# A change to a kernel

A Trainium2 kernel in raw Bass. Each change is traced through the code before it is run; then its result is given, and at the end why.

## The kernel

This version passes the check below. Parts that the changes do not touch are left out, as marked.

~~~python
from contextlib import ExitStack
import concourse.bass as bass
from concourse import mybir
P = 128
F32 = mybir.dt.float32
F32R = mybir.dt.float32r
I32 = mybir.dt.int32
U32 = mybir.dt.uint32
ALU = mybir.AluOpType
ACT = mybir.ActivationFunctionType
CH = 256
BATCH = 64
CUTS = (0, 4, 7, 10, 13)
XPOS = 1
PACE = 0.9
XPOS = 1
PACE = 0.9
AHEAD = 8
def dlrm(nc, x, cat, emb, bw, bb, tw, tb, out):
    S, ND = x.shape
    T, V, E = emb.shape
    F = T + 1
    NCH, NB = S // CH, S // BATCH
    G = CH // 4
    GPB = BATCH * T // P
    STEPS = CH // 16
    NI = S * T // P
    IR = NI // 4
    D0, D1, D2 = (w.shape[1] for w in bw)
    H0, H1, H2, H3, _ = (w.shape[1] for w in tw)
    KX = tw[0].shape[0]
    XK = [min(P, KX - k * P) for k in range((KX + P - 1) // P)]
    assert E == P and D2 == P and GPB == CUTS[-1] and GPB * P == BATCH * T
    assert (26 * IR) % 26 == 0 and (P * IR) % T == 0
    with ExitStack() as ctx:
        def sb(name, shape, dt=F32):
            return ctx.enter_context(nc.sbuf_tensor(name, shape, dt))
        def psum(name, shape):
            return ctx.enter_context(nc.psum_tensor(name, shape, F32))
        def sem(name):
            return ctx.enter_context(nc.semaphore(name))
        unit = 512
        NU = (4 * H0 + 8 * H1 + 8 * H2 + 4 * H3) // unit
        w_hi = sb("w_hi", [P, NU * unit], F32R)
        w_lo = sb("w_lo", [P, NU * unit], F32R)
        w_last = sb("w_last", [P, 2])
        base = [0, 4 * H0, 4 * H0 + 8 * H1, 4 * H0 + 8 * H1 + 8 * H2]
        b_bot = sb("b_bot", [P, (D0 + D1 + D2) // P])
        b_top = sb("b_top", [P, (H0 + H1 + H2 + H3) // P])
        b_last = sb("b_last", [1, 1])
        ident = sb("ident", [P, P])
# ... lines 52 to 55 left out
        bottom = sb("bottom", [P, S])
        rows = sb("rows", [P, GPB, E])
        feat = sb("feat", [P, BATCH, 32])
        gram = sb("gram", [P, F, G])
        xin = sb("xin", [P, 2, 4, CH], F32R)
        act_f = sb("act_f", [P, 2, CH])
        stage = sb("stage", [P, 2, unit])
        ybuf = sb("ybuf", [1, CH])
        arena = sb("arena", [P, 6144], F32R)
        h0 = arena[:, 0:4096].rearrange("p (a t n) -> p a t n", a=2, t=8)
        h1 = arena[:, 4096:6144].rearrange("p (a t n) -> p a t n", a=2, t=4)
        h2 = h0[:, :, 4:8]
        h3 = stage[:, 0, :].rearrange("p (t n) -> p t n", t=2)
        wb0 = arena[:, 0:512]
        wb1 = arena[:, 512:2560].rearrange("p (a k n) -> p a k n", a=2, k=4)
        wb2 = arena[:, 2560:3072].rearrange("p (a k n) -> p a k n", a=2, k=2)
        x1 = arena[:, 3072:5120].rearrange("p (a t n) -> p a t n", a=2, t=4)
        x2 = arena[:, 5120:6144].rearrange("p (a t n) -> p a t n", a=2, t=2)
        xT = xin[:].rearrange("p a k n -> p (a k n)")
        rows_flat = rows[:].rearrange("p i e -> p (i e)")
        cat_i = rows_flat[0:IR, 0:512].bitcast(I32)
        cat_f = rows_flat[0:IR, 512:1024]
        cat_w = rows_flat[0:IR, 1024:1536]
        gram_flat = gram[:].rearrange("p f g -> p (f g)")
        raw1 = gram_flat[:, 0:4 * D1]
        raw2 = gram_flat[:, 4 * D1:4 * D1 + 2 * D2]
        raw0 = act_f[:].rearrange("p a n -> p (a n)")
        x_raw = gram_flat[:, 1280:1280 + 16 * ND].rearrange("p (b d) -> p b d", d=ND)
        x_rep = bottom[:].rearrange("p (b q r) -> p b q r", b=16, q=4)
        Z = nc.dram_tensor("gram_scratch", (P, F, G), F32, kind="Internal").ap()
        Zv = Z.rearrange("(j m) f g -> m f j g", j=4)
        ps_t = psum("ps_t", [P, 2, 512])
        ps_g = psum("ps_g", [P, 2, 512])
        ps_m = psum("ps_m", [P, 2, 512])
        ps_a = psum("ps_a", [P, 2, 512])
        const_done = sem("const_done")
        zero_done = sem("zero_done")
        cat_in = sem("cat_in")
        x_loaded = sem("x_loaded")
        wb_in = sem("wb_in")
# ... lines 96 to 99 left out
        idx_ready = sem("idx_ready")
        idx_copied = sem("idx_copied")
        steps_begun = sem("steps_begun")
        x_turned = sem("x_turned")
        xT_step = sem("xT_step")
        wb_step = sem("wb_step")
        stage_in = [sem(f"stage_in{i}") for i in range(2)]
        w_split = sem("w_split")
        w_high = sem("w_high")
        gathered = [sem(f"gathered{i}") for i in range(4)]
# ... lines 110 to 113 left out
        z_written = sem("z_written")
        pairs_in = [sem(f"pairs_in{i}") for i in range(3)]
        x_high = sem("x_high")
        x_ready = sem("x_ready")
        bot_mm = sem("bot_mm")
        bot_ev = sem("bot_ev")
        bot_high = sem("bot_high")
        bot_split = sem("bot_split")
        mlp_mm = sem("mlp_mm")
        mlp_ev = sem("mlp_ev")
        h_high = sem("h_high")
        h_split = sem("h_split")
        l2_step = sem("l2_step")
        y_out = sem("y_out")
        PRE = 3
        OUTS = ([("L0", m) for m in range(PRE, 8)] + [("L1", m) for m in range(8)] +
                [("L2", m) for m in range(4)] + [("N0", m) for m in range(PRE)] +
                [("L3", m) for m in range(2)] + [("L4", 0)])
        NO = len(OUTS)
        SPLIT = [o for o in OUTS if o[0] in ("L0", "L1", "L2", "N0")]
        NS = len(SPLIT)
        MM = [o for o in OUTS if o[0] in ("L0", "L1", "N0", "L3")]
        NM = len(MM)
        assert NS % 2 == 0 and NM % 2 == 0
        def out_no(c, o):
            return PRE + c * NO + OUTS.index(o) + 1
        def split_no(c, o):
            return PRE + c * NS + SPLIT.index(o) + 1
        def half(o, of):
            return (PRE + of.index(o)) % 2
# ... lines 144 to 165 left out
        ORDER = body_order()
        LEFT = STEPS - AHEAD
        def body_items(last, preps):
            for o in ORDER:
                if last and o[0] in ("N0", "X"):
                    continue
                if o[0] == "prep" and o[1] > preps:
                    continue
                yield o
        READS = []
        row = 0
        for m in range(T):
            f = m + 1
# ... lines 179 to 187 left out
        def jg(ap):
            return ap.rearrange("p (g j) -> p j g", j=4)
        @block.sync
        def _(sp):
            sp.dma_start(cat_i, cat.rearrange("s t -> (s t)").rearrange("(b a q) -> a b q", a=IR, q=P))\
                .then_inc(cat_in, 16)
            sp.wait_ge(zero_done, 1)
            sp.dma_start(x_raw, x.rearrange("(p b) d -> p b d", b=16)).then_inc(x_loaded, 16)
            for q in range(4):
                sp.dma_start(raw0[32 * q:32 * q + 16, :], bw[0]).then_inc(wb_in, 16)
            sp.dma_start(raw1.rearrange("p (k n) -> p k n", k=4), bw[1].rearrange("(k p) n -> p k n", p=P))\
                .then_inc(wb_in, 16)
            sp.dma_start(raw2.rearrange("p (k n) -> p k n", k=2), bw[2].rearrange("(k p) n -> p k n", p=P))\
                .then_inc(wb_in, 16)
            ctx.enter_context(nc.allow_non_contiguous_dma(reason="biases and last weights, once"))
            col = 0
            for b in bb:
                n = b.shape[0] // P
                sp.dma_start(b_bot[:, col:col + n], b.rearrange("(k p) -> p k", p=P)).then_inc(bias_in, 16)
                col += n
            col = 0
            for b in tb[:4]:
                n = b.shape[0] // P
                sp.dma_start(b_top[:, col:col + n], b.rearrange("(k p) -> p k", p=P)).then_inc(bias_in, 16)
                col += n
            sp.dma_start(b_last[:], tb[4].rearrange("(a b) -> a b", a=1)).then_inc(bias_in, 16)
            sp.dma_start(w_last[:], tw[4].rearrange("(k p) n -> p (k n)", p=P)).then_inc(bias_in, 16)
            u = 0
            for w in tw[:4]:
                K, N = w.shape
                per = min(N, unit)
                step = unit // per
                for k in range(0, (K + P - 1) // P, step):
                    for n in range(0, N, per):
                        if u >= 2:
                            sp.wait_ge(w_split, u - 1)
                        rows_here = min(P, K - k * P)
                        src = w[k * P:k * P + step * rows_here, n:n + per].rearrange("(k p) n -> p k n", k=step)
                        dst = stage[0:rows_here, u % 2, :].rearrange("p (k n) -> p k n", k=step)
                        sp.dma_start(dst, src).then_inc(stage_in[u % 2], 16)
                        u += 1
            assert u == NU
            def relayout(c, first=False):
                sp.wait_ge(gram_out, (c + 1) * STEPS)
                if not first:
                    for k in range(3):
                        sp.wait_ge(pairs_in[k], c * reads[k] * 16)
                sp.dma_start(Z, gram[:]).then_inc(z_written, 16)
                if first:
                    sp.wait_ge(bot_mm, 7 * NCH)
                else:
                    sp.wait_ge(mlp_mm, out_no(c - 1, ("L0", 7)))
                sp.wait_ge(z_written, (c + 1) * 16)
                for k, p0, n, m, f in READS:
                    dst = xin[p0:p0 + n, 1, 1 + k, :].bitcast(F32).rearrange("p (j g) -> p j g", j=4)
                    sp.dma_start(dst, Zv[m, f:f + n]).then_inc(pairs_in[k], 16)
            relayout(0, True)
            with sp.Fori(0, NCH - 1) as c:
                relayout(c + 1)
            sp.wait_ge(y_out, NCH * 16)
        @block.gpsimd
        def _(pool):
            nc.gpsimd.memset(raw0, 0.0).then_inc(zero_done, 1)
            nc.gpsimd.iota(idx_now[:, 0, :], [[-2, GPB]], base=T, channel_multiplier=1).then_inc(const_done, 1)
            nc.gpsimd.memset(ident[:], 0.0).then_inc(zero_done, 1)
            pool.wait_ge(zero_done, 2)
            nc.gpsimd.affine_select(out=ident[:], in_=ident[:], compare_op=ALU.not_equal, fill=1.0, base=0,
                                    pattern=[[-1, P]], channel_multiplier=1).then_inc(const_done, 1)
            nc.gpsimd.memset(feat[:, :, F:], 0.0).then_inc(zero_done, 1)
            table = emb.rearrange("t v e -> (t v) e")
            pool.wait_ge(idx_ready, 1)
            def batch(b, side, first=False):
                nc.gpsimd.tensor_copy(idx_now[:, side, :], idx[:, bass.ds(b * GPB, GPB)]).then_inc(idx_copied, 1)
                pool.wait_ge(idx_copied, b + 1)
                for k in range(4):
                    if not first:
                        pool.wait_ge(rows_turned, (b - 1) * 4 + k + 1)
                    pool.sem_inc(steps_begun, 1)
                    for i in range(CUTS[k], CUTS[k + 1]):
                        nc.gpsimd.indirect_dma_start(
                            rows[:, i, :], None, table,
                            bass.IndirectOffsetOnAxis(ap=idx_now[:, side, i:i + 1].bitcast(U32), axis=0),
                        ).then_inc(gathered[k], 16)
            batch(0, 0, True)
            batch(1, 1)
            with pool.Fori(1, NB // 2) as i:
                batch(i * 2, 0)
                batch(i * 2 + 1, 1)
        @block.scalar
        def _(act):
            def gram_quad(n, col, side):
                act.wait_ge(gram_done, n + 1)
                src = ps_g[:, side, 0:16 * F].rearrange("p (g j f) -> p j f g", g=4, j=4)
                for j in range(4):
                    a = 32 * j
                    last = nc.scalar.copy(gram[a:a + 32, :, bass.ds(col, 4)], src[a:a + 32, j])
                last.then_inc(gram_out, 1)
            act.wait_ge(bias_in, 9 * 16)
            def bottom_chunk(c):
                for i in range(7):
                    act.wait_ge(bot_mm, c * 7 + i + 1)
                    if i < 6:
                        act.wait_ge(bot_split, c * 6 + max(i - 1, 0))
                        nc.scalar.activation(act_f[:, i % 2, :], ps_m[:, i % 2, 0:CH], ACT.Relu,
                                             bias=b_bot[:, i:i + 1]).then_inc(bot_ev, 1)
                    else:
                        nc.scalar.activation(bottom[:, bass.ds(c * CH, CH)], ps_a[:, 0, 0:CH], ACT.Relu,
                                             bias=b_bot[:, i:i + 1]).then_inc(bot_ev, 1)
            with act.Fori(0, 4) as i:
                bottom_chunk(i * 2)
                gram_quad(i * 4, i * 16, 0)
                bottom_chunk(i * 2 + 1)
                for k in range(1, 4):
                    gram_quad(i * 4 + k, i * 16 + 4 * k, k % 2)
            act.wait_ge(z_written, 16)
            for n in range(STEPS, STEPS + AHEAD - 1):
                gram_quad(n, 4 * (n % STEPS), n % 2)
            def to_split(o, c, src, bias, no=None):
                if no is None:
                    act.wait_ge(h_split, split_no(c, o) - 2)
                    slot = half(o, SPLIT)
                else:
                    if no >= 2:
                        act.wait_ge(h_split, no - 1)
                    slot = no % 2
                nc.scalar.activation(act_f[:, slot, :], src, ACT.Relu, bias=b_top[:, bias:bias + 1])\
                    .then_inc(mlp_ev, 1)
# ... lines 315 to 317 left out
            def body(c, last, preps):
                for o in body_items(last, preps):
# ... lines 320 to 328 left out
                    elif o == ("A", 7):
                        for t in range(4):
                            act.wait_ge(mlp_mm, out_no(c, ("L2", t | 1)))
                            to_split(("L2", t), c, ps_a[:, t // 2, (t % 2) * CH:(t % 2 + 1) * CH], 16 + t)
                    elif kind == "L3":
                        act.wait_ge(mlp_mm, out_no(c, o) - 3 * last)
                        nc.scalar.activation(h3[:, m, :], ps_m[:, half(o, MM) ^ last, 0:CH], ACT.Relu,
                                             bias=b_top[:, 20 + m:21 + m]).then_inc(mlp_ev, 1)
                    elif kind == "L4":
                        act.wait_ge(mlp_mm, out_no(c, o) - 3 * last)
                        act.wait_ge(y_out, c * 16)
                        nc.scalar.activation(ybuf[0:1, :].rearrange("p (g j) -> p j g", j=4),
                                             ps_a[0:1, 0, 0:CH].rearrange("p (j g) -> p j g", j=4),
                                             ACT.Identity, bias=b_last[0:1, 0:1]).then_inc(mlp_ev, 1)
                        act.wait_ge(mlp_ev, out_no(c, o) - 3 * last)
                        act.dma_start(out[bass.ds(c * CH, CH), :].rearrange("s o -> o s"), ybuf[0:1, :])\
                            .then_inc(y_out, 16)
            with act.Fori(0, NCH - 2) as c:
                body(c, 0, STEPS)
# ... lines 348 to 350 left out
        def _(dve):
# ... lines 352 to 354 left out
            for t in (4 * T, 2 * T, T):
# ... lines 356 to 360 left out
                step += 2
            dve.wait_ge(offs_step, step)
            nc.vector.tensor_scalar(offs[:], offs[:], float(V), None, ALU.mult).then_inc(offs_step, 1)
            dve.wait_ge(cat_in, 16)
            nc.vector.tensor_scalar(cat_w, cat_i, 0.0, float(V), ALU.is_lt, ALU.mult).then_inc(cat_step, 1)
            dve.wait_ge(cat_step, 1)
            nc.vector.tensor_tensor(cat_f, cat_i, cat_w, ALU.add).then_inc(cat_step, 1)
            dve.wait_ge(cat_step, 2)
            nc.vector.tensor_scalar(cat_f, cat_f, 0.0, float(V - 1), ALU.max, ALU.min).then_inc(cat_step, 1)
            nc.vector.memset(bottom[:], 0.0).then_inc(xT_step, 1)
            dve.wait_ge(idx_turned, 1)
            dve.wait_ge(offs_step, step + 1)
            nc.vector.tensor_tensor(idx[:].rearrange("p (c k) -> p c k", k=GPB),
                                    ps_m[:, 0, 0:NI].rearrange("p (c k) -> p c k", k=GPB),
                                    offs[:].unsqueeze(1).to_broadcast([P, NI // GPB, GPB]),
                                    ALU.add).then_inc(idx_ready, 1)
            dve.wait_ge(x_loaded, 16)
            dve.wait_ge(xT_step, 1)
            for q in range(4):
                nc.vector.tensor_copy(x_rep[:, :, q, 0:ND], x_raw).then_inc(xT_step, 1)
            dve.wait_ge(wb_in, 6 * 16)
            nc.vector.tensor_copy(wb0, raw0).then_inc(wb_step, 1)
            nc.vector.tensor_copy(wb1[:, 0], raw1.rearrange("p (k n) -> p k n", k=4)).then_inc(wb_step, 1)
            nc.vector.tensor_copy(wb2[:, 0], raw2.rearrange("p (k n) -> p k n", k=2)).then_inc(wb_step, 1)
            dve.wait_ge(wb_step, 3)
            for q in (1, 3):
                a = 32 * q
                nc.vector.tensor_tensor(wb0[a:a + 32], raw0[a:a + 32], wb0[a:a + 32].bitcast(F32),
                                        ALU.subtract).then_inc(wb_step, 1)
            nc.vector.tensor_tensor(wb1[:, 1], raw1.rearrange("p (k n) -> p k n", k=4),
                                    wb1[:, 0].bitcast(F32), ALU.subtract).then_inc(wb_step, 1)
            nc.vector.tensor_tensor(wb2[:, 1], raw2.rearrange("p (k n) -> p k n", k=2),
                                    wb2[:, 0].bitcast(F32), ALU.subtract).then_inc(wb_step, 1)
            xTv = xT.rearrange("d (p b) -> d b p", b=16)
            for k in range(4):
                ps = (ps_t, ps_g)[k // 2][:, k % 2, :].rearrange("d (b p) -> d b p", b=4)
                dst = xTv[:, 4 * k:4 * k + 4, :]
                dve.wait_ge(x_turned, k + 1)
                nc.vector.tensor_copy(dst, ps).then_inc(xT_step, 1)
                dve.wait_ge(xT_step, 6 + 2 * k)
                nc.vector.tensor_tensor(dst[64:128], ps[64:128], dst[64:128].bitcast(F32), ALU.subtract)\
                    .then_inc(xT_step, 1)
            def split(high, low, src, high_done, no, done):
                nc.vector.tensor_copy(high, src).then_inc(high_done, 1)
                dve.wait_ge(high_done, no)
                nc.vector.tensor_tensor(low, src, high.bitcast(F32), ALU.subtract).then_inc(done, 1)
            def weights(u0):
                for s in range(2):
                    dve.wait_ge(stage_in[s], (u0 + 2) * 8)
                    cols = bass.ds((u0 + s) * unit, unit)
                    split(w_hi[:, cols], w_lo[:, cols], stage[:, s, :], w_high, u0 + s + 1, w_split)
            def bottom_chunk(c):
                for i in range(6):
                    dve.wait_ge(bot_ev, c * 7 + i + 1)
                    x, t = (x1, i) if i < 4 else (x2, i - 4)
                    split(x[:, 0, t, :], x[:, 1, t, :], act_f[:, i % 2, :], bot_high, c * 6 + i + 1, bot_split)
            def features(n, b, k, first=False):
                at, end = P * CUTS[k], P * CUTS[k + 1]
                if not first:
                    dve.wait_ge(gram_done, n - 2)
                s0, s1 = -(-at // T), -(-end // T)
                cols = feat[:, :, 0:F]
                nc.vector.tensor_copy(cols[:, s0:s1, 0], bottom[:, bass.ds(b * BATCH + s0, s1 - s0)])
                dve.wait_ge(rows_turned, n + 1)
                src = ps_t[:, k % 2, 0:end - at]
                last = None
                if at % T:
                    m = T - at % T
                    nc.vector.tensor_copy(cols[:, s0 - 1, F - m:F], src[:, 0:m])
                whole = end // T - s0
                m = s0 * T - at
                last = nc.vector.tensor_copy(cols[:, s0:s0 + whole, 1:F],
                                             src[:, m:m + whole * T].rearrange("p (s f) -> p s f", f=T))
                m += whole * T
                if m < end - at:
                    last = nc.vector.tensor_copy(cols[:, s1 - 1, 1:1 + end - at - m], src[:, m:end - at])
                last.then_inc(feat_ready, 1)
            def lead(i, first=False):
                bottom_chunk(i * 2)
                if first:
                    dve.wait_ge(bot_ev, 7)
                for k in range(4):
                    weights(i * 8 + 2 * k)
                    features(i * 4 + k, i, k, first)
                    if k == 1:
                        bottom_chunk(i * 2 + 1)
            lead(0, True)
            with dve.Fori(1, 4) as i:
                lead(i)
            for u in range(32, NU, 2):
                weights(u)
            dve.wait_ge(bot_ev, 7 * NCH)
            for n in range(STEPS, STEPS + AHEAD):
                features(n, n // 4, n % 4)
            def layer_input(c, first=False):
                if first:
                    dve.wait_ge(bot_mm, 7 * NCH)
                else:
                    dve.wait_ge(mlp_mm, out_no(c - 1, ("L0", 7)))
                view = lambda ap: ap.rearrange("p (j g) -> p j g", j=4)
                split(view(xin[:, 0, 0, :]), view(xin[:, 1, 0, :]),
                      bottom[:, bass.ds(c * CH, CH)].rearrange("p (g j) -> p j g", j=4),
                      x_high, c * 4 + 1, x_ready)
                for k in range(1, 4):
                    dve.wait_ge(pairs_in[k - 1], (c + 1) * (reads[k - 1] * 16))
                    rows_k = XK[k]
                    raw = xin[0:rows_k, 1, k, :]
                    nc.vector.tensor_copy(xin[0:rows_k, 0, k, :], raw.bitcast(F32)).then_inc(x_high, 1)
                    dve.wait_ge(x_high, c * 4 + k + 1)
                    nc.vector.tensor_tensor(raw, raw.bitcast(F32), xin[0:rows_k, 0, k, :].bitcast(F32),
                                            ALU.subtract).then_inc(x_ready, 1)
            def h_tile(dst, t, slot, no):
                dve.wait_ge(h_split_src[0], no[0])
                split(dst[:, 0, t, :], dst[:, 1, t, :], act_f[:, slot, :], h_high, no[1], h_split)
# ... lines 475 to 498 left out
        def _(pe):
            pe.wait_ge(const_done, 2)
            pe.wait_ge(cat_step, 3)
            for b in range(4):
                last = nc.tensor.transpose(ps_m[:, 0, b * IR:(b + 1) * IR], cat_f[:, b * P:(b + 1) * P],
                                           ident[0:IR, 0:IR])
            last.then_inc(idx_turned, 1)
            pe.wait_ge(xT_step, 5)
            for k in range(4):
                ps = (ps_t, ps_g)[k // 2]
                for b in range(4):
                    last = nc.tensor.transpose(ps[:, k % 2, b * P:(b + 1) * P],
                                               bottom[:, (4 * k + b) * P:(4 * k + b + 1) * P], ident[:])
                last.then_inc(x_turned, 1)
            def product(acc, whi, wlo, xhi, xlo, start, stop, shared=False):
                nc.tensor.matmul(acc, whi, xhi, start=start, stop=False, skip_group_check=shared)
                nc.tensor.matmul(acc, whi, xlo, start=False, stop=False, skip_group_check=shared)
                return nc.tensor.matmul(acc, wlo, xhi, start=False, stop=stop, skip_group_check=shared)
            def bottom_chunk(c):
                pe.wait_ge(bot_ev, c * 7)
                for i in range(4):
                    if i >= 2:
                        pe.wait_ge(bot_ev, c * 7 + i - 1)
                    nc.tensor.matmul(ps_m[:, i % 2, 0:CH], wb0[:, i * P:(i + 1) * P],
                                     xT[:, bass.ds(c * CH, CH)], start=True, stop=True).then_inc(bot_mm, 1)
                for i in range(4, 6):
                    pe.wait_ge(bot_ev, c * 7 + i - 1)
                    m = slice((i - 4) * P, (i - 3) * P)
                    for k in range(4):
                        if i == 4:
                            pe.wait_ge(bot_split, c * 6 + k + 1)
                        last = product(ps_m[:, i % 2, 0:CH], wb1[:, 0, k, m], wb1[:, 1, k, m],
                                       x1[:, 0, k, :], x1[:, 1, k, :], k == 0, k == 3)
                    last.then_inc(bot_mm, 1)
                for k in range(2):
                    pe.wait_ge(bot_split, c * 6 + 5 + k)
                    last = product(ps_a[:, 0, 0:CH], wb2[:, 0, k, :], wb2[:, 1, k, :],
                                   x2[:, 0, k, :], x2[:, 1, k, :], k == 0, k == 1)
                last.then_inc(bot_mm, 1)
            def turn(n, b, k, first=False):
                if not first:
                    pe.wait_ge(feat_ready, n - 1)
                pe.wait_ge(gathered[k], (b + 1) * (16 * (CUTS[k + 1] - CUTS[k])))
                for i in range(CUTS[k], CUTS[k + 1]):
                    a = P * (i - CUTS[k])
                    last = nc.tensor.transpose(ps_t[:, k % 2, a:a + P], rows[:, i, :], ident[:])
                last.then_inc(rows_turned, 1)
            def gram_products(n, k, first=False):
                pe.wait_ge(feat_ready, n + 1)
                if not first:
                    pe.wait_ge(gram_out, n - 1)
                for g in range(4):
                    four = feat[:, 16 * k + 4 * g:16 * k + 4 * g + 4, :]
                    last = nc.tensor.matmul(ps_g[:, k % 2, g * 4 * F:(g + 1) * 4 * F],
                                            four.rearrange("p s f -> p (s f)"), four[:, :, 0:F],
                                            start=True, stop=True)
                last.then_inc(gram_done, 1)
            pe.wait_ge(wb_step, 7)
            pe.wait_ge(zero_done, 3)
            pe.wait_ge(xT_step, 13)
            def lead(i, first=False):
                bottom_chunk(i * 2)
                turn(i * 4, i, 0, first)
                turn(i * 4 + 1, i, 1, first)
                gram_products(i * 4, 0, first)
                bottom_chunk(i * 2 + 1)
                turn(i * 4 + 2, i, 2)
                gram_products(i * 4 + 1, 1, first)
                turn(i * 4 + 3, i, 3)
                gram_products(i * 4 + 2, 2)
                gram_products(i * 4 + 3, 3)
            lead(0, True)
            with pe.Fori(1, 4) as i:
                lead(i)
            for n in range(STEPS, STEPS + AHEAD):
                turn(n, n // 4, n % 4)
                if n > STEPS:
                    gram_products(n - 1, (n - 1) % 4)
            def layer(acc, layer_no, N, m, tiles, x, ready=None):
                for k in range(tiles):
                    if ready is not None:
                        ready(k)
                    K = XK[k] if layer_no == 0 else P
                    cols = slice(base[layer_no] + k * N + m * P, base[layer_no] + k * N + (m + 1) * P)
                    last = product(acc, w_hi[0:K, cols], w_lo[0:K, cols], x[0:K, 0, k, :], x[0:K, 1, k, :],
                                   k == 0, k == tiles - 1)
                return last
# ... lines 586 to 612 left out
                        def h0_ready(k):
                            if k == 0:
                                pe.wait_ge(h_split, split_no(c, ("L0", PRE)) - 1)
                            elif k >= PRE:
                                pe.wait_ge(h_split, split_no(c, ("L0", k)))
# ... lines 618 to 643 left out
_INS = ["r_numerical", "r_cat_features", "L0_rec_emb_tables"] + \
    [f"L0_rec_b{p}{i}" for p in "wb" for i in range(3)] + [f"L0_rec_t{p}{i}" for p in "wb" for i in range(5)]
def kernel(**inputs):
# ... lines 647 to 651 left out
    for name in _INS:
        a = np.ascontiguousarray(inputs[name])
        arrays[f"in_{name}"] = a
        aps.append(nc.dram_tensor(f"in_{name}", a.shape, mybir.dt.from_np(a.dtype), kind="ExternalInput").ap())
    x, cat, emb = aps[:3]
    out = nc.dram_tensor("out_y", (x.shape[0], 1), F32, kind="ExternalOutput").ap()
# ... lines 658 to 660 left out
~~~

## The check

Each version is built for the chip and then run in the instruction-level simulator with its race detector on. The run must end, and the outputs must be finite and agree with the reference within bounds. A version can fail by a data race, a semaphore race, a deadlock, NaN or inf, wrong values, a read of memory that it has not written, or a refusal by the build. The simulator fills memory that was never written with NaN and refuses most reads of bytes that still belong to an earlier tile. The race detector takes semaphore waits and drains, with what follows from them, as order. Queue order serves between TensorE's matmuls and transposes, except in the row-tile case below; on another engine it does not order a compute instruction's write after an earlier compute instruction's read, whatever the distance. It also counts as data races, when nothing orders them, two engines on one PSUM bank and 32-partition quadrant, reads included; two matmuls from different row tiles of one tiling mode into one bank and quadrant; and two Pool instructions in which different Q7 cores both read or both write the same 16 partitions, the cores being counted from each operand's start partition. A wait on an engine's compute instruction covers its earlier compute instructions. Most reads of SBUF or PSUM bytes last written under another tensor's name are refused, padding included.

## Change 1, to the kernel above

~~~diff
--- before.py
+++ after.py
@@ -57,31 +57,30 @@
         rows = sb("rows", [P, GPB, E])
         feat = sb("feat", [P, BATCH, 32])
         gram = sb("gram", [P, F, G])
-        xin = sb("xin", [P, 2, 4, CH], F32R)
         act_f = sb("act_f", [P, 2, CH])
         stage = sb("stage", [P, 2, unit])
         ybuf = sb("ybuf", [1, CH])
+        with nc.sbuf_tensor("early", [P, 7936], F32) as early:
+            xT = early[:, 0:S]
+            wb0 = early[0:16, S:S + D0]
+            wb1 = early[:, S + 512:S + 1536].rearrange("p (k n) -> p k n", k=4)
+            wb2 = early[:, S + 1536:S + 1792].rearrange("p (k n) -> p k n", k=2)
+            x1 = early[:, S + 1792:S + 2816].rearrange("p (t n) -> p t n", t=4)
+            x2 = early[:, S + 2816:S + 3328].rearrange("p (t n) -> p t n", t=2)
+            slots = [stage[:, 0, :], stage[:, 1, :], act_f[:].rearrange("p a n -> p (a n)")] + \
+                [early[:, S + 3328 + k * unit:S + 3328 + (k + 1) * unit] for k in range(5)]
         arena = sb("arena", [P, 6144], F32R)
+        xin = sb("xin", [P, 2, 4, CH], F32R)
         h0 = arena[:, 0:4096].rearrange("p (a t n) -> p a t n", a=2, t=8)
         h1 = arena[:, 4096:6144].rearrange("p (a t n) -> p a t n", a=2, t=4)
         h2 = h0[:, :, 4:8]
         h3 = stage[:, 0, :].rearrange("p (t n) -> p t n", t=2)
-        wb0 = arena[:, 0:512]
-        wb1 = arena[:, 512:2560].rearrange("p (a k n) -> p a k n", a=2, k=4)
-        wb2 = arena[:, 2560:3072].rearrange("p (a k n) -> p a k n", a=2, k=2)
-        x1 = arena[:, 3072:5120].rearrange("p (a t n) -> p a t n", a=2, t=4)
-        x2 = arena[:, 5120:6144].rearrange("p (a t n) -> p a t n", a=2, t=2)
-        xT = xin[:].rearrange("p a k n -> p (a k n)")
         rows_flat = rows[:].rearrange("p i e -> p (i e)")
         cat_i = rows_flat[0:IR, 0:512].bitcast(I32)
         cat_f = rows_flat[0:IR, 512:1024]
         cat_w = rows_flat[0:IR, 1024:1536]
         gram_flat = gram[:].rearrange("p f g -> p (f g)")
-        raw1 = gram_flat[:, 0:4 * D1]
-        raw2 = gram_flat[:, 4 * D1:4 * D1 + 2 * D2]
-        raw0 = act_f[:].rearrange("p a n -> p (a n)")
-        x_raw = gram_flat[:, 1280:1280 + 16 * ND].rearrange("p (b d) -> p b d", d=ND)
-        x_rep = bottom[:].rearrange("p (b q r) -> p b q r", b=16, q=4)
+        x_raw = gram_flat[:, 0:16 * ND].rearrange("p (b d) -> p b d", d=ND)
         Z = nc.dram_tensor("gram_scratch", (P, F, G), F32, kind="Internal").ap()
         Zv = Z.rearrange("(j m) f g -> m f j g", j=4)
         ps_t = psum("ps_t", [P, 2, 512])
@@ -100,10 +99,10 @@
         idx_ready = sem("idx_ready")
         idx_copied = sem("idx_copied")
         steps_begun = sem("steps_begun")
+        tiles_begun = sem("tiles_begun")
         x_turned = sem("x_turned")
         xT_step = sem("xT_step")
-        wb_step = sem("wb_step")
-        stage_in = [sem(f"stage_in{i}") for i in range(2)]
+        stage_in = [sem(f"stage_in{i}") for i in range(len(slots))]
         w_split = sem("w_split")
         w_high = sem("w_high")
         gathered = [sem(f"gathered{i}") for i in range(4)]
@@ -117,8 +116,6 @@
         x_ready = sem("x_ready")
         bot_mm = sem("bot_mm")
         bot_ev = sem("bot_ev")
-        bot_high = sem("bot_high")
-        bot_split = sem("bot_split")
         mlp_mm = sem("mlp_mm")
         mlp_ev = sem("mlp_ev")
         h_high = sem("h_high")
@@ -172,6 +169,12 @@
                 if o[0] == "prep" and o[1] > preps:
                     continue
                 yield o
+        TAIL = []
+        for n in range(AHEAD):
+            TAIL.append(("prep", STEPS + n))
+            if n % 2 == 0 and n < 8:
+                TAIL.append(("bottom", 4 + n // 2))
+        assert AHEAD >= 7
         READS = []
         row = 0
         for m in range(T):
@@ -191,14 +194,10 @@
         def _(sp):
             sp.dma_start(cat_i, cat.rearrange("s t -> (s t)").rearrange("(b a q) -> a b q", a=IR, q=P))\
                 .then_inc(cat_in, 16)
-            sp.wait_ge(zero_done, 1)
             sp.dma_start(x_raw, x.rearrange("(p b) d -> p b d", b=16)).then_inc(x_loaded, 16)
-            for q in range(4):
-                sp.dma_start(raw0[32 * q:32 * q + 16, :], bw[0]).then_inc(wb_in, 16)
-            sp.dma_start(raw1.rearrange("p (k n) -> p k n", k=4), bw[1].rearrange("(k p) n -> p k n", p=P))\
-                .then_inc(wb_in, 16)
-            sp.dma_start(raw2.rearrange("p (k n) -> p k n", k=2), bw[2].rearrange("(k p) n -> p k n", p=P))\
-                .then_inc(wb_in, 16)
+            sp.dma_start(wb0, bw[0]).then_inc(wb_in, 16)
+            sp.dma_start(wb1, bw[1].rearrange("(k p) n -> p k n", p=P)).then_inc(wb_in, 16)
+            sp.dma_start(wb2, bw[2].rearrange("(k p) n -> p k n", p=P)).then_inc(wb_in, 16)
             ctx.enter_context(nc.allow_non_contiguous_dma(reason="biases and last weights, once"))
             col = 0
             for b in bb:
@@ -219,12 +218,12 @@
                 step = unit // per
                 for k in range(0, (K + P - 1) // P, step):
                     for n in range(0, N, per):
-                        if u >= 2:
-                            sp.wait_ge(w_split, u - 1)
+                        if u >= len(slots):
+                            sp.wait_ge(w_split, u - len(slots) + 1)
                         rows_here = min(P, K - k * P)
                         src = w[k * P:k * P + step * rows_here, n:n + per].rearrange("(k p) n -> p k n", k=step)
-                        dst = stage[0:rows_here, u % 2, :].rearrange("p (k n) -> p k n", k=step)
-                        sp.dma_start(dst, src).then_inc(stage_in[u % 2], 16)
+                        dst = slots[u % len(slots)][0:rows_here].rearrange("p (k n) -> p k n", k=step)
+                        sp.dma_start(dst, src).then_inc(stage_in[u % len(slots)], 16)
                         u += 1
             assert u == NU
             def relayout(c, first=False):
@@ -234,7 +233,7 @@
                         sp.wait_ge(pairs_in[k], c * reads[k] * 16)
                 sp.dma_start(Z, gram[:]).then_inc(z_written, 16)
                 if first:
-                    sp.wait_ge(bot_mm, 7 * NCH)
+                    sp.wait_ge(w_split, NU)
                 else:
                     sp.wait_ge(mlp_mm, out_no(c - 1, ("L0", 7)))
                 sp.wait_ge(z_written, (c + 1) * 16)
@@ -244,15 +243,18 @@
             relayout(0, True)
             with sp.Fori(0, NCH - 1) as c:
                 relayout(c + 1)
-            sp.wait_ge(y_out, NCH * 16)
+            sp.wait_ge(y_out, NCH * 16 + 16)
         @block.gpsimd
         def _(pool):
-            nc.gpsimd.memset(raw0, 0.0).then_inc(zero_done, 1)
+            nc.gpsimd.memset(xT[0:16], 0.0).then_inc(zero_done, 1)
             nc.gpsimd.iota(idx_now[:, 0, :], [[-2, GPB]], base=T, channel_multiplier=1).then_inc(const_done, 1)
             nc.gpsimd.memset(ident[:], 0.0).then_inc(zero_done, 1)
             pool.wait_ge(zero_done, 2)
             nc.gpsimd.affine_select(out=ident[:], in_=ident[:], compare_op=ALU.not_equal, fill=1.0, base=0,
                                     pattern=[[-1, P]], channel_multiplier=1).then_inc(const_done, 1)
+            pool.wait_ge(const_done, 2)
+            nc.gpsimd.memset(xin[64:96, 1, 3, :].bitcast(F32), 0.0).then_inc(zero_done, 1)
+            pool.wait_ge(zero_done, 3)
             nc.gpsimd.memset(feat[:, :, F:], 0.0).then_inc(zero_done, 1)
             table = emb.rearrange("t v e -> (t v) e")
             pool.wait_ge(idx_ready, 1)
@@ -282,26 +284,35 @@
                     a = 32 * j
                     last = nc.scalar.copy(gram[a:a + 32, :, bass.ds(col, 4)], src[a:a + 32, j])
                 last.then_inc(gram_out, 1)
+            xTv = xT[0:ND].rearrange("d (p b) -> d b p", b=16)
+            act.wait_ge(zero_done, 1)
+            for k in range(4):
+                act.wait_ge(x_turned, k + 1)
+                nc.scalar.copy(xTv[:, 4 * k:4 * k + 4, :],
+                               (ps_t, ps_g)[k // 2][0:ND, k % 2, :].rearrange("d (b p) -> d b p", b=4))\
+                    .then_inc(xT_step, 1)
             act.wait_ge(bias_in, 9 * 16)
-            def bottom_chunk(c):
-                for i in range(7):
+            act.sem_inc(y_out, 16)
+            def bottom_part(c, tiles):
+                for i in tiles:
                     act.wait_ge(bot_mm, c * 7 + i + 1)
-                    if i < 6:
-                        act.wait_ge(bot_split, c * 6 + max(i - 1, 0))
-                        nc.scalar.activation(act_f[:, i % 2, :], ps_m[:, i % 2, 0:CH], ACT.Relu,
-                                             bias=b_bot[:, i:i + 1]).then_inc(bot_ev, 1)
-                    else:
-                        nc.scalar.activation(bottom[:, bass.ds(c * CH, CH)], ps_a[:, 0, 0:CH], ACT.Relu,
-                                             bias=b_bot[:, i:i + 1]).then_inc(bot_ev, 1)
+                    dst = x1[:, i, :] if i < 4 else x2[:, i - 4, :] if i < 6 else bottom[:, bass.ds(c * CH, CH)]
+                    nc.scalar.activation(dst, ps_m[:, i % 2, 0:CH] if i < 6 else ps_a[:, 0, 0:CH], ACT.Relu,
+                                         bias=b_bot[:, i:i + 1]).then_inc(bot_ev, 1)
             with act.Fori(0, 4) as i:
-                bottom_chunk(i * 2)
+                bottom_part(i, range(4))
+                bottom_part(i, range(4, 6))
                 gram_quad(i * 4, i * 16, 0)
-                bottom_chunk(i * 2 + 1)
+                bottom_part(i, range(6, 7))
                 for k in range(1, 4):
                     gram_quad(i * 4 + k, i * 16 + 4 * k, k % 2)
-            act.wait_ge(z_written, 16)
-            for n in range(STEPS, STEPS + AHEAD - 1):
-                gram_quad(n, 4 * (n % STEPS), n % 2)
+            for kind, n in TAIL:
+                if kind == "bottom":
+                    bottom_part(n, range(7))
+                elif n > STEPS:
+                    if n == STEPS + 1:
+                        act.wait_ge(z_written, 16)
+                    gram_quad(n - 1, 4 * ((n - 1) % STEPS), (n - 1) % 2)
             def to_split(o, c, src, bias, no=None):
                 if no is None:
                     act.wait_ge(h_split, split_no(c, o) - 2)
@@ -336,7 +347,7 @@
                                              bias=b_top[:, 20 + m:21 + m]).then_inc(mlp_ev, 1)
                     elif kind == "L4":
                         act.wait_ge(mlp_mm, out_no(c, o) - 3 * last)
-                        act.wait_ge(y_out, c * 16)
+                        act.wait_ge(y_out, c * 16 + 16)
                         nc.scalar.activation(ybuf[0:1, :].rearrange("p (g j) -> p j g", j=4),
                                              ps_a[0:1, 0, 0:CH].rearrange("p (j g) -> p j g", j=4),
                                              ACT.Identity, bias=b_last[0:1, 0:1]).then_inc(mlp_ev, 1)
@@ -367,53 +378,21 @@
             nc.vector.tensor_tensor(cat_f, cat_i, cat_w, ALU.add).then_inc(cat_step, 1)
             dve.wait_ge(cat_step, 2)
             nc.vector.tensor_scalar(cat_f, cat_f, 0.0, float(V - 1), ALU.max, ALU.min).then_inc(cat_step, 1)
-            nc.vector.memset(bottom[:], 0.0).then_inc(xT_step, 1)
             dve.wait_ge(idx_turned, 1)
             dve.wait_ge(offs_step, step + 1)
             nc.vector.tensor_tensor(idx[:].rearrange("p (c k) -> p c k", k=GPB),
                                     ps_m[:, 0, 0:NI].rearrange("p (c k) -> p c k", k=GPB),
                                     offs[:].unsqueeze(1).to_broadcast([P, NI // GPB, GPB]),
                                     ALU.add).then_inc(idx_ready, 1)
-            dve.wait_ge(x_loaded, 16)
-            dve.wait_ge(xT_step, 1)
-            for q in range(4):
-                nc.vector.tensor_copy(x_rep[:, :, q, 0:ND], x_raw).then_inc(xT_step, 1)
-            dve.wait_ge(wb_in, 6 * 16)
-            nc.vector.tensor_copy(wb0, raw0).then_inc(wb_step, 1)
-            nc.vector.tensor_copy(wb1[:, 0], raw1.rearrange("p (k n) -> p k n", k=4)).then_inc(wb_step, 1)
-            nc.vector.tensor_copy(wb2[:, 0], raw2.rearrange("p (k n) -> p k n", k=2)).then_inc(wb_step, 1)
-            dve.wait_ge(wb_step, 3)
-            for q in (1, 3):
-                a = 32 * q
-                nc.vector.tensor_tensor(wb0[a:a + 32], raw0[a:a + 32], wb0[a:a + 32].bitcast(F32),
-                                        ALU.subtract).then_inc(wb_step, 1)
-            nc.vector.tensor_tensor(wb1[:, 1], raw1.rearrange("p (k n) -> p k n", k=4),
-                                    wb1[:, 0].bitcast(F32), ALU.subtract).then_inc(wb_step, 1)
-            nc.vector.tensor_tensor(wb2[:, 1], raw2.rearrange("p (k n) -> p k n", k=2),
-                                    wb2[:, 0].bitcast(F32), ALU.subtract).then_inc(wb_step, 1)
-            xTv = xT.rearrange("d (p b) -> d b p", b=16)
-            for k in range(4):
-                ps = (ps_t, ps_g)[k // 2][:, k % 2, :].rearrange("d (b p) -> d b p", b=4)
-                dst = xTv[:, 4 * k:4 * k + 4, :]
-                dve.wait_ge(x_turned, k + 1)
-                nc.vector.tensor_copy(dst, ps).then_inc(xT_step, 1)
-                dve.wait_ge(xT_step, 6 + 2 * k)
-                nc.vector.tensor_tensor(dst[64:128], ps[64:128], dst[64:128].bitcast(F32), ALU.subtract)\
-                    .then_inc(xT_step, 1)
             def split(high, low, src, high_done, no, done):
                 nc.vector.tensor_copy(high, src).then_inc(high_done, 1)
                 dve.wait_ge(high_done, no)
                 nc.vector.tensor_tensor(low, src, high.bitcast(F32), ALU.subtract).then_inc(done, 1)
-            def weights(u0):
-                for s in range(2):
-                    dve.wait_ge(stage_in[s], (u0 + 2) * 8)
-                    cols = bass.ds((u0 + s) * unit, unit)
-                    split(w_hi[:, cols], w_lo[:, cols], stage[:, s, :], w_high, u0 + s + 1, w_split)
-            def bottom_chunk(c):
-                for i in range(6):
-                    dve.wait_ge(bot_ev, c * 7 + i + 1)
-                    x, t = (x1, i) if i < 4 else (x2, i - 4)
-                    split(x[:, 0, t, :], x[:, 1, t, :], act_f[:, i % 2, :], bot_high, c * 6 + i + 1, bot_split)
+            def weights(units):
+                for u, s, turn in units:
+                    dve.wait_ge(stage_in[s], turn * 16 + 16)
+                    cols = bass.ds(u * unit, unit)
+                    split(w_hi[:, cols], w_lo[:, cols], slots[s], w_high, u + 1, w_split)
             def features(n, b, k, first=False):
                 at, end = P * CUTS[k], P * CUTS[k + 1]
                 if not first:
@@ -436,25 +415,21 @@
                     last = nc.vector.tensor_copy(cols[:, s1 - 1, 1:1 + end - at - m], src[:, m:end - at])
                 last.then_inc(feat_ready, 1)
             def lead(i, first=False):
-                bottom_chunk(i * 2)
                 if first:
                     dve.wait_ge(bot_ev, 7)
                 for k in range(4):
-                    weights(i * 8 + 2 * k)
+                    weights([(i * 8 + s, s, i) for s in (2 * k, 2 * k + 1)])
                     features(i * 4 + k, i, k, first)
-                    if k == 1:
-                        bottom_chunk(i * 2 + 1)
             lead(0, True)
             with dve.Fori(1, 4) as i:
                 lead(i)
-            for u in range(32, NU, 2):
-                weights(u)
-            dve.wait_ge(bot_ev, 7 * NCH)
+            weights([(u, u % 8, u // 8) for u in range(32, NU)])
+            dve.wait_ge(bot_ev, 14)
             for n in range(STEPS, STEPS + AHEAD):
                 features(n, n // 4, n % 4)
             def layer_input(c, first=False):
                 if first:
-                    dve.wait_ge(bot_mm, 7 * NCH)
+                    dve.wait_ge(bot_ev, 7 * NCH)
                 else:
                     dve.wait_ge(mlp_mm, out_no(c - 1, ("L0", 7)))
                 view = lambda ap: ap.rearrange("p (j g) -> p j g", j=4)
@@ -503,38 +478,43 @@
                 last = nc.tensor.transpose(ps_m[:, 0, b * IR:(b + 1) * IR], cat_f[:, b * P:(b + 1) * P],
                                            ident[0:IR, 0:IR])
             last.then_inc(idx_turned, 1)
-            pe.wait_ge(xT_step, 5)
+            pe.wait_ge(x_loaded, 16)
             for k in range(4):
                 ps = (ps_t, ps_g)[k // 2]
                 for b in range(4):
-                    last = nc.tensor.transpose(ps[:, k % 2, b * P:(b + 1) * P],
-                                               bottom[:, (4 * k + b) * P:(4 * k + b + 1) * P], ident[:])
+                    last = nc.tensor.transpose(ps[0:ND, k % 2, b * P:(b + 1) * P], x_raw[:, 4 * k + b, :],
+                                               ident[:])
                 last.then_inc(x_turned, 1)
             def product(acc, whi, wlo, xhi, xlo, start, stop, shared=False):
                 nc.tensor.matmul(acc, whi, xhi, start=start, stop=False, skip_group_check=shared)
                 nc.tensor.matmul(acc, whi, xlo, start=False, stop=False, skip_group_check=shared)
                 return nc.tensor.matmul(acc, wlo, xhi, start=False, stop=stop, skip_group_check=shared)
-            def bottom_chunk(c):
-                pe.wait_ge(bot_ev, c * 7)
-                for i in range(4):
-                    if i >= 2:
+            def bottom_part(c, tiles, first=False):
+                for i in tiles:
+                    if i == 0 and not first:
+                        pe.wait_ge(bot_ev, c * 7)
+                    elif 2 <= i < 4:
                         pe.wait_ge(bot_ev, c * 7 + i - 1)
-                    nc.tensor.matmul(ps_m[:, i % 2, 0:CH], wb0[:, i * P:(i + 1) * P],
-                                     xT[:, bass.ds(c * CH, CH)], start=True, stop=True).then_inc(bot_mm, 1)
-                for i in range(4, 6):
-                    pe.wait_ge(bot_ev, c * 7 + i - 1)
-                    m = slice((i - 4) * P, (i - 3) * P)
-                    for k in range(4):
-                        if i == 4:
-                            pe.wait_ge(bot_split, c * 6 + k + 1)
-                        last = product(ps_m[:, i % 2, 0:CH], wb1[:, 0, k, m], wb1[:, 1, k, m],
-                                       x1[:, 0, k, :], x1[:, 1, k, :], k == 0, k == 3)
+                    if i < 4:
+                        pe.sem_inc(tiles_begun, 1)
+                    m = slice(i * P, (i + 1) * P) if i < 4 else slice((i - 4) * P, (i - 3) * P)
+                    if i < 4:
+                        last = nc.tensor.matmul(ps_m[:, i % 2, 0:CH], wb0[:, m], xT[0:16, bass.ds(c * CH, CH)],
+                                                start=True, stop=True)
+                    elif i < 6:
+                        if i == 5:
+                            pe.wait_ge(bot_ev, c * 7 + 4)
+                        for k in range(4):
+                            if i == 4:
+                                pe.wait_ge(bot_ev, c * 7 + max(k + 1, 3))
+                            last = nc.tensor.matmul(ps_m[:, i % 2, 0:CH], wb1[:, k, m], x1[:, k, :],
+                                                    start=k == 0, stop=k == 3)
+                    else:
+                        for k in range(2):
+                            pe.wait_ge(bot_ev, c * 7 + 5 + k)
+                            last = nc.tensor.matmul(ps_a[:, 0, 0:CH], wb2[:, k, :], x2[:, k, :],
+                                                    start=k == 0, stop=k == 1)
                     last.then_inc(bot_mm, 1)
-                for k in range(2):
-                    pe.wait_ge(bot_split, c * 6 + 5 + k)
-                    last = product(ps_a[:, 0, 0:CH], wb2[:, 0, k, :], wb2[:, 1, k, :],
-                                   x2[:, 0, k, :], x2[:, 1, k, :], k == 0, k == 1)
-                last.then_inc(bot_mm, 1)
             def turn(n, b, k, first=False):
                 if not first:
                     pe.wait_ge(feat_ready, n - 1)
@@ -553,15 +533,17 @@
                                             four.rearrange("p s f -> p (s f)"), four[:, :, 0:F],
                                             start=True, stop=True)
                 last.then_inc(gram_done, 1)
-            pe.wait_ge(wb_step, 7)
-            pe.wait_ge(zero_done, 3)
-            pe.wait_ge(xT_step, 13)
+            pe.wait_ge(wb_in, 3 * 16)
+            pe.wait_ge(xT_step, 4)
+            pe.wait_ge(idx_ready, 1)
+            pe.wait_ge(zero_done, 4)
             def lead(i, first=False):
-                bottom_chunk(i * 2)
+                bottom_part(i, range(4), first)
                 turn(i * 4, i, 0, first)
+                bottom_part(i, range(4, 6))
                 turn(i * 4 + 1, i, 1, first)
                 gram_products(i * 4, 0, first)
-                bottom_chunk(i * 2 + 1)
+                bottom_part(i, range(6, 7))
                 turn(i * 4 + 2, i, 2)
                 gram_products(i * 4 + 1, 1, first)
                 turn(i * 4 + 3, i, 3)
@@ -570,10 +552,13 @@
             lead(0, True)
             with pe.Fori(1, 4) as i:
                 lead(i)
-            for n in range(STEPS, STEPS + AHEAD):
-                turn(n, n // 4, n % 4)
-                if n > STEPS:
-                    gram_products(n - 1, (n - 1) % 4)
+            for kind, n in TAIL:
+                if kind == "bottom":
+                    bottom_part(n, range(7))
+                else:
+                    turn(n, n // 4, n % 4)
+                    if n > STEPS:
+                        gram_products(n - 1, (n - 1) % 4)
             def layer(acc, layer_no, N, m, tiles, x, ready=None):
                 for k in range(tiles):
                     if ready is not None:
~~~

### Trace

1. Hunks, in the diff's order.
 - Buffers: `early` [P, 7936] F32 opens and closes before `arena` and `xin`. It holds `xT`, `wb0`, `wb1`, `wb2`, `x1`, `x2` and five weight slots. `slots` has eight entries: two halves of `stage`, `act_f`, and five pieces of `early`. `x_raw` moves to the start of `gram`.
 - Semaphores: `tiles_begun` is new; `stage_in` grows from 2 to 8; `wb_step`, `bot_high` and `bot_split` go.
 - `TAIL`: eight prep steps, with bottom chunks 4 to 7 mixed in.
 - sync: x and the bottom weights load directly; the weight ring becomes 8 deep; the first relayout waits on `w_split` at NU; the last wait is `NCH * 16 + 16`.
 - gpsimd: memsets of `xT[0:16]` and `xin[64:96, 1, 3, :]`.
 - scalar: evacuates the x transposes, writes `x1`/`x2`/`bottom` directly, increments `y_out` by 16.
 - vector: loses the bottom splits; `weights` takes (unit, slot, turn).
 - tensor: transposes `x_raw`, runs single FP32 bottom matmuls in parts, and uses `TAIL`.

2. Sizes. MM and OUTS give L0 8 tiles, L1 8, L2 4, L3 2, so H0=1024, H1=1024, H2=512, H3=256. NU = (4096+8192+4096+1024)/512 = 34. The last slot ends at S+3328+2560 = S+5888; with the width 7936, S = 2048, so NCH = 8 and STEPS = 16. `arena` plus `xin` is 8192 columns, as before, and `early` is narrower and released first, so space does not grow.

3. Aliasing. If the allocator puts `arena` where `early` began, `early` covers `arena` and the first 1792 columns of `xin`. `xin[:, 1, 3, :]` starts at 6144+1792 = 7936, just past `early`, so the early memset of it damages no live slot. Does relayout(0) overwrite a slot still in use? It writes `xin[:, 1, 1:]`, from column 7424, which is slot 7; `sp.wait_ge(w_split, NU)` stands before it. The vector engine's own writes of `xin` follow its `weights` calls and a wait on `bot_ev` at 7*NCH.

4. Startup. PE transposes `x_raw` after `x_loaded` 16 and, from its earlier wait, `const_done` 2. Each pair of `ps_t`/`ps_g` halves is a separate 2 KiB bank, so ScalarE reading bank k while PE fills bank k+1 is no collision. `xT[0:ND]` is written after `zero_done` 1, and PE waits `xT_step` 4 before reading it and before reusing `ps_t` and `ps_g`. The vector read of `ps_m` bank 0 for `idx` is closed by `pe.wait_ge(idx_ready, 1)`. `gram` is rewritten by ScalarE only after `x_turned`, which covers the reads of `x_raw`.

5. Bottom MLP, chunk 0. Tiles 0 and 1 use both banks; tile 2 waits `bot_ev` 1, tile 3 waits 2. Tile 4 waits max(k+1, 3) = 3, 3, 3, 4, so bank 0 has been evacuated after tile 2 and `x1` tile 3 is ready for k=3. Tile 5 waits 4. Tile 6 waits 5 and 6. Chunk 1 starts at `bot_ev` 7. Can ScalarE overwrite `x1` while PE still reads it? It waits `bot_mm` 8 for chunk 1 tile 0, and PE's matmuls complete in program order, as the Trainium skill's TensorE page states, so all chunk 0 reads are done. The operands are FP32 in SBUF and the outputs fit one bank.

6. Features. Batches 0 to 3 are samples 0 to 255, all in chunk 0, awaited at `bot_ev` 7. TAIL steps 16 to 23 are batches 4 and 5, samples 256 to 383, in chunk 1, awaited at 14. Chunk 1 is made in lead trip 1, so the wait can be met. Layer input waits for 56.

7. Weight ring, semaphores. Slot s receives units s, s+8, and so on; unit u is loaded after `w_split` reaches u-7, meaning unit u-8 has been split. The vector wait for turn t is 16t+16 on that slot's own semaphore, so no two in-flight transfers share one. Unit 32 uses slot 0, turn 4, wait 80; five loads went there. The counts agree.

8. Weight ring, bytes. The question is whether every partition read has been written. The load writes `slots[u % len(slots)][0:rows_here]` with `rows_here = min(P, K - k * P)`. The read is `split(w_hi[:, cols], w_lo[:, cols], slots[s], ...)`, over all 128 partitions.
 - For L0, per=512 and step=1; k runs 0 to 3 with n = 0, 512. Units 0 and 1 are k=0, 2 and 3 are k=1, 4 and 5 are k=2, and 6 and 7 are k=3.
 - KX is 128 plus 27*26/2 = 351, thus 479, if the top input is exactly the bottom output and the pairs; then `rows_here` is 95. The shape itself is not printed, but the memset of partitions 64 to 95 in the last `xin` tile points to 95 or 96 as well.
 - Before the change, unit 6 went to half 0 of `stage`, already filled on all 128 partitions by units 0, 2 and 4. Partitions from `rows_here` to 127 held stale but written data.
 - Now unit 6 goes to slot 6 and unit 7 to slot 7, each for the first time.

9. Does anything else write those bytes first? Slot 6 is `early` columns 6912 to 7423 and slot 7 columns 7424 to 7935. The memset of `xT[0:16]` reaches columns 0 to 2047. `wb1`, `wb2`, `x1` and `x2` end at column S+3328 = 5376. The unseen lines are unchanged and the old code has no name `early` or `slots`, so they cannot fill these slots under that name. The next loads of slots 6 and 7 are units 14 and 15, full L1 tiles, but they wait for `w_split` 7 and 8, after the reads in question. Partitions from `rows_here` to 127 are thus unwritten at the read, on every schedule.

10. When it is reached: `lead(0, True)`, k=3, calls `weights` with units 6 and 7. The copy `nc.vector.tensor_copy(high, src)` reads unit 6's unwritten rows. PE uses only `w_hi[0:K, cols]` with K = XK[3], so the bad rows of `w_hi` never enter a product. The fault is the read itself, not a polluted output; this separates it from wrong values.

11. Remaining places. `act.sem_inc(y_out, 16)` raises every threshold by 16, and both waits were raised to match. `tiles_begun` has no printed wait. `zero_done` counts 4 memsets and PE waits 4. Pool's pair of memsets is ordered by `zero_done` 3. The first relayout's wait on NU is met because `weights` for units 32 and 33 precedes the tail features and needs only sync's earlier loads. No cycle appears.

12. Weighing. One certain fault stands: the first use of slots 6 and 7 carries the short K tile, and the split reads the full height. Nothing earlier on the printed lines fails. NaN on the way is the neighbouring outcome, since the unwritten rows hold NaN and are copied, but the read of never-written memory comes first. The forecast is a refusal of that read.

Verdict before the run: it reads memory that it has not written, or goes out of bounds (chance of passing: 5 in 100).

### Result

The version deadlocked.

~~~text
DeadlockException: Deadlock detected!
simulate(): machine quiescent with 29 timeline(s) still parked — deadlock:
  Core 0: ACT waits for PE, PE waits for DVE, DVE waits for ACT.
  The program has branches, so an instruction said to be still to come may never run.
  Core 0: ACT is stuck at I-4455 (FusedRegOps, just before kernel.py:285): gram_done (Sem131) is 0 and must be >= 1. PE I-2286 (Matmult, kernel.py:532) would add 1, but comes 3 instructions after I-2283, where PE is stuck; 39 more instructions would add to it.
  Core 0: PE is stuck at I-2283 (Matmult, kernel.py:532): feat_ready (Sem130) is 0 and must be >= 1. DVE I-1261 (TensorCopy, kernel.py:415) would add 1, but comes 7 instructions after I-1250, where DVE is stuck; 39 more instructions would add to it.
  Core 0: DVE is stuck at I-1250 (EventSemaphore, just before kernel.py:388): bot_ev (Sem140) is 6 and must be >
~~~

## Trying a fix

ACT is parked in `gram_quad` at `gram_done` 0, needing 1. PE would add it in `gram_products(0, 0, True)`, but is parked at `feat_ready` 0, needing 1. DVE adds that in `features`, behind its wait on `bot_ev`, which is 6; the message is cut there, but `lead(0, True)` asks for 7. ACT gives six increments in `range(4)` and `range(4, 6)`; the seventh belongs to tile 6. The change put `bottom_part(i, range(6, 7))` after `gram_quad(i * 4, i * 16, 0)` on ACT and after `gram_products(i * 4, 0, first)` on PE, so both engines wait for the gram that needs tile 6. A repair must put tile 6 first on both queues; moving it on one leaves the circle closed. Dropping the DVE wait would let features read unwritten `bottom`. `TAIL` runs whole chunks, so it needs no such mend.

~~~diff
--- before.py
+++ after.py
@@ -303,6 +303,6 @@
                 bottom_part(i, range(4))
                 bottom_part(i, range(4, 6))
+                bottom_part(i, range(6, 7))
                 gram_quad(i * 4, i * 16, 0)
-                bottom_part(i, range(6, 7))
                 for k in range(1, 4):
                     gram_quad(i * 4 + k, i * 16 + 4 * k, k % 2)
@@ -543,6 +543,6 @@
                 bottom_part(i, range(4, 6))
                 turn(i * 4 + 1, i, 1, first)
+                bottom_part(i, range(6, 7))
                 gram_products(i * 4, 0, first)
-                bottom_part(i, range(6, 7))
                 turn(i * 4 + 2, i, 2)
                 gram_products(i * 4 + 1, 1, first)
~~~

Tile 6 now needs only `bot_ev` 5 and 6, which ACT gives before any gram wait, so `bot_ev` reaches 7 and DVE goes on. Counts, space and the order of bottom tiles stay as they were. The main risk is the fault of steps 8 to 10, hidden until now because DVE stopped before its first `weights` call: slots 6 and 7 likely have unwritten partitions when units 6 and 7 are split. That risk outweighs the rest. Chance of passing: 27 in 100.

The patched version read memory that it had not written, or went out of bounds.

~~~text
RuntimeError: Attempt to read data for sbuf tensor early (id: 24) accessed memory that's partially uninitialized
~~~

### A second try, on top of the first

The deadlock is gone, and the fault it hid now shows: the message names `early` and partly uninitialized memory, as steps 8 to 10 found. For L0 the loop gives two units to each K tile, so units 6 and 7 are k = 3 and load only `rows_here = min(P, K - k * P)` partitions. The eight-deep ring puts them into slots 6 and 7 of `early` at first use, while `weights` splits all 128 partitions. Formerly they reused halves of `stage` already filled by full tiles. Units 8 to 33 are full tiles, and the first six are too. A repair must fill the missing rows or not read them. `layer` takes only `w_hi[0:K, cols]` and `w_lo[0:K, cols]` with `XK[3]`, so limiting this first split to `XK[3]` rows suffices, without a memset or a new wait before the loads.

~~~diff
--- before.py
+++ after.py
@@ -389,9 +389,10 @@
                 dve.wait_ge(high_done, no)
                 nc.vector.tensor_tensor(low, src, high.bitcast(F32), ALU.subtract).then_inc(done, 1)
-            def weights(units):
+            def weights(units, rows_here=P):
                 for u, s, turn in units:
                     dve.wait_ge(stage_in[s], turn * 16 + 16)
                     cols = bass.ds(u * unit, unit)
-                    split(w_hi[:, cols], w_lo[:, cols], slots[s], w_high, u + 1, w_split)
+                    split(w_hi[0:rows_here, cols], w_lo[0:rows_here, cols], slots[s][0:rows_here],
+                          w_high, u + 1, w_split)
             def features(n, b, k, first=False):
                 at, end = P * CUTS[k], P * CUTS[k + 1]
@@ -419,5 +420,6 @@
                     dve.wait_ge(bot_ev, 7)
                 for k in range(4):
-                    weights([(i * 8 + s, s, i) for s in (2 * k, 2 * k + 1)])
+                    weights([(i * 8 + s, s, i) for s in (2 * k, 2 * k + 1)],
+                            XK[3] if first and k == 3 else P)
                     features(i * 4 + k, i, k, first)
             lead(0, True)
~~~

The split of units 6 and 7 now covers exactly the loaded rows, and later uses of those slots follow full loads. Counts, waits and space are unchanged. The upper rows of `w_hi` and `w_lo` in those columns stay unwritten, but the printed products never read them; a left-out line likely does not either. What remains is a fault further on, in the tail or where `arena` and `xin` take over the bytes of `early`; the printed waits there appear sound. Chance of passing: 77 in 100.

The patched version passed the check.

The runs confirm both repairs in turn, the reordering freeing the deadlock and the row limit clearing the read; it was not run on a chip. Both cure. By the printed products, the rows that the second leaves out never reached a result, so it meets the check's rule on reads and changes no printed product. The first gives up placing tile 6 behind Gram step 0 in all four lead trips, though only trip 0 needed it. "which ACT gives before any gram wait" holds for trip 0; later trips' increments follow the preceding trip's `gram_quad` calls.

## Why change 1 failed

The rule, from the code and the message: an engine stopped at a wait does not reach its later instructions, so nothing that the wait depends on may be queued behind it. Before the change the lead ran a whole `bottom_chunk(i * 2)` ahead of any Gram step.

The second rule is the check's own: a vector copy's read must find every partition that it covers written, even if no product uses the result.

A chip would hang on the first fault too: the Trainium skill's page on hangs lists unsatisfiable semaphore waits as a cause.

The trace in hindsight. Step 11 went wrong with "No cycle appears", and with its claim that the first relayout's wait on NU is met: DVE stops before its first `weights` call. Step 6 was wrong to say that the wait for 14 can be met, since lead trip 1, which makes chunk 1, is never reached. Step 6 had recorded that batches 0 to 3 are "awaited at `bot_ev` 7" without asking where PE and ACT stand when increment 7 falls due. Step 5 traced tile 6 as if it followed tile 5 directly. Reading `lead` on PE and DVE beside ACT's `Fori` loop would have shown 6 increments before the Gram step and a wait for 7.

Steps 8 to 10 found a real but later fault: the first try's run met a read of unwritten bytes of `early`, and the patched version, which limits that split, passed. Step 12 was wrong to call it the one certain fault, to find nothing earlier failing and to forecast a refusal of that read, which the version of change 1 never reaches. The runs do not settle whether the tile has step 8's 95 rows; the patched version uses `XK[3]` and needs no number.

To carry over. When a change splits a stage and interleaves its parts with a consumer on several engines, count, engine by engine, the increments issued before each wait, from trip 0 on. A threshold that needs the last part must not guard the work that the last part is queued behind.
